# A change to a kernel

A Trainium2 kernel in raw Bass. Each change is traced through the code before it is run; then its result is given, and at the end why.

## The inputs

The reference program's inputs, by name, type and shape:

~~~text
L0_attn_a_hidden_states: float32 [8, 1024, 128]
L0_attn_a_conv_w: float32 [128, 4]
L0_attn_a_Wq: float32 [128, 64]
L0_attn_a_Wk: float32 [128, 64]
L0_attn_a_Wv: float32 [128, 128]
L0_attn_a_Wb: float32 [128, 4]
L0_attn_a_Wg: float32 [128, 128]
L0_attn_a_norm_w: float32 [32]
L0_attn_a_Wo: float32 [128, 128]
L0_attn_b_W_rkv: float32 [128, 384]
L0_attn_b_b_rkv: float32 [384]
L0_attn_b_W_o: float32 [128, 128]
L0_attn_b_b_o: float32 [128]
L0_attn_b_nu_log: float32 [128]
L0_attn_b_gamma_log: float32 [128]
L0_ffn_router_w: float32 [8, 128]
L0_ffn_w_fc: float32 [8, 128, 512]
L0_ffn_b_fc: float32 [8, 512]
L0_ffn_w_proj: float32 [8, 512, 128]
L0_ffn_b_proj: float32 [8, 128]
~~~

## The kernel

This version passes the check below. Parts that the changes do not touch are left out, as marked.

~~~python
from contextlib import ExitStack
# ... lines 2 to 7 stand in the diff
AXX = mybir.AxisListType.X
P = 128
D = 128
HEADS = 4
DK = 16
DKP = 32
DV = 32
RH = DV + DK
C = 32
Q = P // C
SUB = 16
# ... lines 19 to 22 left out
def bc(ap, axis, n):
    v = ap.unsqueeze(axis)
    shape = list(v.shape)
    shape[axis] = n
    return v.to_broadcast(shape)
class Chain:
    def __init__(self, eng, sem):
        self.eng, self.sem, self.base, self.k = eng, sem, 0, 0
    def mark(self, ins):
        ins.then_inc(self.sem, 1)
        self.k += 1
    def link(self, ins):
        self.mark(ins)
# ... lines 36 to 43 stand in the diff
        self.base, self.k = self.done + n * self.per, 0
def hybrid_kernel(nc, ap, out, phases=4):
    B, L, _ = ap["hidden"].shape
    NB = B * L // P
    BPB = L // P
    E, _, HID = ap["w_fc"].shape
    HC = HID // P
    GB = 4
    GT = GB * P
    NG = NB // GB
    GPB = BPB // GB
    assert GPB == 2
    NPROJ = 2 * HEADS * DK + 2 * HEADS * DV + HEADS
# ... lines 57 to 64 stand in the diff
        x = sb("x", [NB, D])
        ident = sb("ident", [P])
        bd32 = sb("bd32", [P])
        m_gp = sb("m_gp", [2, C])
        neg_half = sb("neg_half", [NB])
        e_col = sb("e_col", [1])
        iota8 = sb("iota8", [E])
# ... lines 72 to 74 left out
        wo = sb("wo", [D])
        normw = sb("normw", [DV])
        w_rkv = sb("w_rkv", [3 * D])
        b_rkv = sb("b_rkv", [3])
        w_o = sb("w_o", [D])
        bo_row = sb("bo_row", [D])
        nu_col = sb("nu_col", [1])
        ga_col = sb("ga_col", [1])
        lam = sb("lam", [4])
        router = sb("router", [P])
        routerT = sb("routerT", [E])
        bfc_rows = sb("bfc_rows", [P])
# ... lines 87 to 93 stand in the diff
        unused = sb("unused", [1])
# ... lines 95 to 144 stand in the diff
        idxf = sb("idxf", [GB, 8])
        dlt = sb("dlt", [GB])
        tnh = sb("tnh", [GB])
# ... lines 148 to 166 stand in the diff
                SEMS[name] = sem(name)
            return SEMS[name]
        block = ctx.enter_context(nc.Block())
        out_v = out.rearrange("b (n p) c -> p (b n) c", p=P)
        x_v = ap["hidden"].rearrange("b (n p) c -> b p n c", p=P)
# ... lines 172 to 175 left out
        T_POST = 2 * (NCH // 2) + 2
        SLOTS = 2 * NCH + 14
        BK_S, BK_U, BK_O, BK_P = 4, 5, 6, 7
        def spread(act, ring, src, count):
            for q in range(Q):
# ... lines 181 to 187 stand in the diff
            kw = HEADS * DK
            vw = HEADS * DV
            loads = [
                (conv_w[:, :], ap["conv_w"]),
                (w_all[:, 0:kw], ap["Wk"]), (w_all[:, kw:2 * kw], ap["Wq"]),
                (w_all[:, V0:V0 + vw], ap["Wv"]), (w_all[:, G0:G0 + vw], ap["Wg"]),
                (w_all[:, B0:NPROJ], ap["Wb"]), (wo[:, :], ap["Wo"]),
                (normw[:, :], ap["norm_w"].partition_broadcast(P)),
                (w_rkv[:, :], ap["W_rkv"]), (b_rkv[:, :], ap["b_rkv"].rearrange("(t p) -> p t", p=P)),
                (w_o[:, :], ap["W_o"]), (bo_row[0:1, :], ap["b_o"].rearrange("(a n) -> a n", a=1)),
                (nu_col[:, :], ap["nu_log"].rearrange("(p a) -> p a", a=1)),
# ... lines 199 to 205 stand in the diff
                for dst, src in loads:
                    sp.dma_start(dst, src).then_inc(s("w_in"), 16)
            sp.wait_ge(s("x_in"), 16)
            for b in range(1, B):
                sp.dma_start(x[:, b * BPB:(b + 1) * BPB, :], x_v[b]).then_inc(s("x_in"), 16)
# ... lines 211 to 217 stand in the diff
                sp.wait_ge(s("experts_in"), 32)
                with sp.Fori(0, NG) as g:
                    sp.dma_start(out_v[:, bass.ds(g * GB, GB), :], x[:, bass.ds(g * GB, GB), :]).then_inc(s("stored"), 16)
            sp.wait_ge(s("stored"), 16 * NG)
        @block.gpsimd
        def _(pool):
            ch = Chain(pool, s("pool_chain"))
            pool.memset(ident[:, :], 0.0)
# ... lines 226 to 228 left out
            pool.memset(yT[:, 0:3], 0.0)
            pool.memset(kn[:, :, :, :], 0.0)
            pool.memset(qn[:, :, :, :], 0.0)
            pool.memset(wp[:, :, :, :], 0.0)
            pool.memset(t_p[:, :, :], 0.0)
            pool.memset(m_gp[:, :, :], 1.0)
            for v in (t_bd, g_bd, p_bd):
                pool.memset(v[:, :, :, :], 0.0)
            ch.link(pool.memset(bd32[:, :], 1.0))
            pool.affine_select(out=ident[:, :], in_=ident[:, :], compare_op=ALU.not_equal, fill=1.0,
                               base=0, pattern=[[-1, P]], channel_multiplier=1)
            t_diag = t_p[:, :, :]
            pool.affine_select(out=t_diag, in_=t_diag, compare_op=ALU.not_equal, fill=1.0,
                               base=0, pattern=[[1, C], [-1, C]], channel_multiplier=0)
# ... lines 243 to 245 left out
            ch.link(pool.affine_select(out=quad, in_=quad, compare_op=ALU.is_ge, fill=0.0,
                                       base=0, pattern=[[-C, Q], [0, C]], channel_multiplier=1))
            ch.link(pool.affine_select(out=quad, in_=quad, compare_op=ALU.is_ge, fill=0.0,
                                       base=C - 1, pattern=[[C, Q], [0, C]], channel_multiplier=-1))
            for q in range(Q):
                r = slice(C * q, C * q + C)
                pool.affine_select(out=m_gp[r, 0, :], in_=m_gp[r, 0, :], compare_op=ALU.is_ge, fill=0.0,
                                   base=SUB - 1, pattern=[[0, C]], channel_multiplier=-1)
                ins = pool.affine_select(out=m_gp[r, 1, :], in_=m_gp[r, 1, :], compare_op=ALU.is_ge, fill=0.0,
                                         base=0, pattern=[[1, C]], channel_multiplier=-1)
            ch.link(ins)
            pool.memset(m_gp[:, 0, 0:SUB], 0.0).then_inc(s("consts"), 1)
            pool.wait_ge(s("w_in"), 16 * N_W)
# ... lines 259 to 264 left out
            pool.tensor_scalar(half_br[:, :], b_rkv[:, 0:1], 0.5, None, ALU.mult).then_inc(s("lam_ready"), 1)
# ... lines 266 to 296 left out
            def moe_pool(m):
                with pool.Fori(0, NG) as g:
                    pool.wait_ge(s(f"moe{m}_var"), g + 1)
                    pool.tensor_tensor(rstd[:, 0:GB], rstd[:, 0:GB], neg_half[:, 0:GB], ALU.pow)\
                        .then_inc(s(f"moe{m}_rstd"), 1)
# ... lines 302 to 310 left out
        def _(ve):
# ... lines 312 to 314 left out
            def variances(n0, nb, var_sem):
                for j in range(nb):
                    ins = ve.bn_stats(stats[:, j, :], x[:, bass.ds(n0 + j, 1), :].rearrange("p a c -> p (a c)"))
                ch.link(ins)
                carry_wait()
                for j in range(nb):
                    ins = ve.bn_aggr(mv[:, j, :], stats[:, j, :])
                ch.link(ins)
                ve.tensor_scalar(rstd[:, 0:nb], mv[:, 0:nb, 1], LN_EPS, None, ALU.add).then_inc(s(var_sem), 1)
            def normalise(n0, nb, rstd_sem, rstd_at, y_sem):
                ve.wait_ge(s(rstd_sem), rstd_at)
                for j in range(nb):
                    ve.tensor_scalar(y[:, j, :], x[:, bass.ds(n0 + j, 1), :].rearrange("p a c -> p (a c)"),
                                     mv[:, j, 0:1], rstd[:, j:j + 1], ALU.subtract, ALU.mult).then_inc(s(y_sem), 1)
            ve.wait_ge(s("consts"), 1)
            ve.wait_ge(s("w_in"), 16 * N_W)
            def front(b, t):
# ... lines 332 to 337 left out
                if 0 <= half < GPB:
                    ve.wait_ge(s("d_yT"), b * GPB + GPB)
                    for k in (2 * tap, 2 * tap + 1):
# ... lines 341 to 343 left out
                        else:
                            ins = ve.scalar_tensor_tensor(cv[:, half, :], src, conv_w[:, k:k + 1], cv[:, half, :],
# ... lines 346 to 350 left out
                if t == T_NORM:
# ... lines 352 to 355 left out
                    ve.tensor_scalar(ss[:, :, :], ss[:, :, :], NORM_MIN_SQ, None, ALU.max).then_inc(s("d_ss"), 1)
# ... lines 357 to 362 left out
                if t == T_NORM + 2:
                    ve.wait_ge(s("d_rn"), b + 1)
                    for dst, c0, h0 in ((kn, 0, 0), (qn, HEADS * DK, HEADS)):
                        ve.tensor_tensor(dst[:, :, :, 0:DK],
                                         kqv[:, :, c0:c0 + HEADS * DK].rearrange("p n (h d) -> p n h d", d=DK),
                                         bc(rn[:, :, h0:h0 + HEADS], 3, DK), ALU.mult).then_inc(s("d_kn"), 1)
                if t == T_NORM + 3:
                    ve.wait_ge(s("d_kn"), 2 * b + 2)
                    ve.tensor_tensor(R[:, :, :, DV:RH], kn[:, :, :, 0:DK], bc(beta[:, :, :], 3, DK),
                                     ALU.mult).then_inc(s("d_R"), 1)
                n = t - T_GRAM
                if 0 <= n < BPB:
                    ve.wait_ge(s("d_gram"), b * BPB + n + 1)
                    ve.tensor_tensor(n_c[:, n], ps[:, 0:HEADS, 0:C], bc(nbeta[:, n, :], 2, C), ALU.mult)
                    ve.tensor_tensor(gp[:, n].rearrange("p h z i -> p h (z i)"), ps[:, 0:HEADS, 0:2 * C],
                                     bc(m_gp[:, :, :].rearrange("p z i -> p (z i)"), 1, HEADS),
                                     ALU.mult).then_inc(s("d_gp"), 1)
# ... lines 380 to 387 left out
                if i == SUB:
                    ve.transpose(t_c[:, :, :, :].rearrange("p n h i -> p i (n h)"), t_p[:, :, :]).then_inc(s("d_inv"), 1)
                n = t - T_APPLY - 1
                if 0 <= n < BPB:
                    ve.wait_ge(s("d_z"), b * BPB + n + 1)
                    ve.tensor_tensor(zv[:, n % 2], ps[:, 1, 0:HEADS * RH].rearrange("p (h d) -> p h d", h=HEADS),
                                     bc(beta[:, n, :], 2, RH), ALU.mult).then_inc(s("d_zv"), 1)
                n = t - T_APPLY - 2
                if 0 <= n < BPB:
# ... lines 397 to 400 left out
                    ve.tensor_tensor(wp[:, n, :, 0:DK], yv[:, n % 2, :, DV:RH], w_ps[:, :, DV:RH],
                                     ALU.subtract).then_inc(s("d_uw"), 1)
            def chain(b, t):
                c = t // 2
                if t == 0:
                    ve.memset(S[:, 0, :], 0.0).then_inc(s("d_S"), 1)
                    ve.wait_ge(s("d_hand_pool"), b + 1)
                    ve.wait_ge(s("d_hand_act"), b + 1)
                if c < NCH and t % 2 == 0:
# ... lines 410 to 414 left out
                    ve.tensor_tensor(u[r, n % 2, :], c_ub[r, n, :], ps[r, BK_U, 0:P], ALU.subtract).then_inc(s("d_u"), 1)
                if c + 1 < NCH and t % 2 == 1:
                    ve.wait_ge(s("d_ku"), b * (NCH - 1) + c + 1)
                    if c + 1 >= NS:
                        ve.wait_ge(s("d_o"), b * BPB + (c + 1 - NS) // Q + 1)
                    ve.tensor_tensor(S[:, (c + 1) % NS, :], ps[:, BK_S, 0:P], bd32[:, :], ALU.mult).then_inc(s("d_S"), 1)
                for half, t0 in enumerate((T_POST, 2 * NCH + 2)):
# ... lines 422 to 431 left out
                    if t == t0 + 2:
                        ch.link(ve.tensor_tensor(gs4, gs4, bc(normw[:, :], 1, GB * HEADS), ALU.mult))
                    if t == t0 + 3:
                        ch.link(ve.tensor_tensor(c_gs[:, blocks, :], c_gs[:, blocks, :], o[:, blocks, :], ALU.mult))
                    if t == t0 + 4:
                        ve.wait_ge(s("d_ro"), b * GPB + half + 1)
                        ve.tensor_tensor(o[:, blocks, :].rearrange("p n (h d) -> p (n h) d", d=DV), gs4,
                                         bc(ro[:, half], 2, DV), ALU.mult).then_inc(s("d_og"), 1)
                    if t == t0 + 9:
                        ve.wait_ge(s("d_out"), b * GPB + half + 1)
                        xg = x[:, bass.ds(b * BPB + half * GB, GB), :]
                        ve.tensor_tensor(xg, xg, ps[:, BK_P, :].rearrange("p (n c) -> p n c", n=GB), ALU.add)\
# ... lines 444 to 446 left out
            with ve.Fori(0, B - 1) as i:
                ch.enter(i, 2 + 2 * 3 + 2 + 1 + 1 + (SUB - 1) * 2 + 2 * 4)
                for t in range(SLOTS):
                    chain(i, t)
                    front(i + 1, t)
                ch.leave(B - 1)
            for t in range(SLOTS):
# ... lines 454 to 465 stand in the diff
                        ins = ve.max(top[:, j, :], lg[:, j, :])
                    ch.link(ins)
                    carry_wait()
# ... lines 469 to 512 stand in the diff
            if phases >= 3:
                kk, kv, u1, u2, rr = l_k, l_kv, l_u1, l_u2, l_r
                with ve.Fori(0, B) as b:
                    ch.enter(b, 2 + 7)
                    variances(b * BPB, BPB, "l_var")
                    normalise(b * BPB, BPB, "l_rstd", b + 1, "l_y")
                    for half in range(GPB):
                        ve.wait_ge(s("l_k"), b * GPB + half + 1)
                        hs = slice(half * GT, half * GT + GT)
                        ins = ve.scalar_tensor_tensor(kv[:, hs], ps[:, 4 + 3 * half, :], b_rkv[:, 2:3], kk[:, hs],
                                                      ALU.add, ALU.mult)
                    ch.link(ins)
                    decay = lam[:, 0:1].to_broadcast([P, L])
                    ve.tensor_tensor_scan(u1, decay, kv, 0.0, ALU.mult, ALU.add)
                    ch.link(ve.tensor_tensor_scan(u2, decay, kk, 0.0, ALU.mult, ALU.add))
                    ve.scalar_tensor_tensor(u1, kv, lam[:, 1:2], u1, ALU.mult, ALU.add)
                    ch.link(ve.scalar_tensor_tensor(u2, kk, lam[:, 1:2], u2, ALU.mult, ALU.add))
                    ch.link(ve.tensor_scalar(u2, u2, 1e-6, None, ALU.add))
                    ch.link(ve.reciprocal(u2, u2))
                    ch.link(ve.tensor_tensor(u1, u1, u2, ALU.mult))
                    ch.link(ve.tensor_scalar(rr, rr, 0.5, 0.5, ALU.mult, ALU.add))
                    ve.tensor_tensor(u1, u1, rr, ALU.mult).then_inc(s("l_xT"), 1)
# ... lines 535 to 541 left out
                ve.sem_inc(s("phase_done"), 1)
# ... lines 543 to 545 left out
        def _(act):
            act.dma_start(w_fc[:, :, :], ap["w_fc"].rearrange("e c h -> c e h")).then_inc(s("experts_in"), 16)
            act.dma_start(w_pr[:, :, :], ap["w_proj"].rearrange("e (c p) n -> p (e c) n", p=P))\
                .then_inc(s("experts_in"), 16)
            act.wait_ge(s("setup_T"), 1)
            act.copy(routerT[:, :], ps[:, 0, 0:E])
            act.copy(bfcT[:, :], ps[:, 0, 128:128 + E * HC]).then_inc(s("setup_sb"), 1)
            def front(b, t):
                if t == T_T:
                    for half in range(GPB):
                        act.wait_ge(s("d_T"), b * GPB + half + 1)
                        act.copy(yT[:, 3 + half * GT:3 + (half + 1) * GT], ps[:, half, :]).then_inc(s("d_yT"), 1)
                for half in range(GPB):
                    if t == T_CONV + 2 * half + 2:
                        act.wait_ge(s("d_conv"), b * GPB + half + 1)
                        act.activation(hT[:, half * GT:(half + 1) * GT], cv[:, half, :], ACT.Silu).then_inc(s("d_h"), 1)
                n = t - T_PROJ
                if 0 <= n < BPB:
# ... lines 564 to 566 left out
                    act.activation(gs[:, n, :], ps[:, n % 4, G0:B0], ACT.Silu).then_inc(s("d_kqv"), 1)
# ... lines 568 to 577 left out
                if NR <= n < BPB:
                    act.wait_ge(s("d_z"), b * BPB + n - NR + 1)
# ... lines 580 to 585 left out
                if NR <= n < BPB:
                    act.wait_ge(s("d_w"), b * BPB + n - NR + 1)
# ... lines 588 to 600 left out
            def chain(b, t):
                if t == 0:
# ... lines 603 to 605 left out
                    act.copy(c_gs[:, :, :], gs[:, :, :]).then_inc(s("d_hand_act"), 1)
                    act.wait_ge(s("d_hand_pool"), b + 1)
                    for n in range(2):
                        spread(act, p_bd[:, n], c_p[:, n], s("d_pbd"))
                n = t // (2 * Q) + 1
                if t % (2 * Q) == 0 and 2 <= n < BPB:
                    act.wait_ge(s("d_o"), b * BPB + n - 1)
                    spread(act, p_bd[:, n % 2], c_p[:, n], s("d_pbd"))
                n = t // (2 * Q) - 1
                if t % (2 * Q) == 0 and 0 <= n < BPB:
                    act.wait_ge(s("d_o"), b * BPB + n + 1)
                    act.copy(o[:, n, :], ps[:, BK_O, 0:P]).then_inc(s("d_osb"), 1)
                for half, t0 in enumerate((T_POST, 2 * NCH + 2)):
                    if t == t0 + 6:
                        act.wait_ge(s("d_oT"), b * GPB + half + 1)
                        act.copy(oT[:, :], ps[:, BK_P, :]).then_inc(s("d_oTs"), 1)
            for t in range(SLOTS):
                front(0, t)
            with act.Fori(0, B - 1) as i:
                for t in range(SLOTS):
                    chain(i, t)
                    front(i + 1, t)
# ... lines 628 to 659 stand in the diff
                act.sem_inc(s("l_xT"), 1)
# ... lines 661 to 667 stand in the diff
                        act.wait_ge(s("l_rkv"), b * GPB + half + 1)
                        act.activation(rr[:, hs], ps[:, 2 + 3 * half, :], ACT.Tanh, bias=half_br[:, :], scale=0.5)
                        act.activation(kk[:, hs], ps[:, 3 + 3 * half, :], ACT.Exp, bias=b_rkv[:, 1:2]).then_inc(s("l_k"), 1)
            if phases >= 4:
                moe_scalar(1)
        @block.tensor
        def _(pe):
            pe.wait_ge(s("consts"), 1)
            pe.wait_ge(s("w_in"), 16 * N_W)
            pe.transpose(ps[:, 0, 0:E], router[0:E, :], ident[0:E, 0:E])
            pe.transpose(ps[:, 0, 128:128 + E * HC], bfc_rows[0:E * HC, :], ident[0:E * HC, 0:E * HC])\
                .then_inc(s("setup_T"), 1)
            pe.wait_ge(s("setup_sb"), 1)
            def front(b, t):
                if t == T_T:
                    for n in range(BPB):
                        pe.wait_ge(s("d_y"), b * BPB + n + 1)
                        ins = pe.transpose(ps[:, n // GB, (n % GB) * P:(n % GB + 1) * P], y[:, n, :], ident[:, :])
# ... lines 686 to 753 left out
            def chain(b, t):
# ... lines 755 to 760 left out
                if c < NCH and t % 2 == 0:
# ... lines 762 to 768 left out
                    pe.matmul(ps[r, BK_O, 0:P], c_qT[:, n, r], S[:, c % NS, :], start=True, stop=False,
                              skip_group_check=True)
                if c < NCH and t % 2 == 1:
                    pe.wait_ge(s("d_u"), b * NCH + c + 1)
                    if c + 1 < NCH:
                        pe.matmul(ps[:, BK_S, 0:P], c_kn[r, n, :], u[r, n % 2, :],
                                  start=(c == 0), stop=True, skip_group_check=True).then_inc(s("d_ku"), 1)
                    if q == Q - 1:
                        pe.wait_ge(s("d_pbd"), b * BPB + n + 1)
                        for h in range(HEADS):
                            cols = slice(DV * h, DV * h + DV)
                            ins = pe.matmul(ps[:, BK_O, cols], p_bd[:, n % 2, h, :], u[:, n % 2, cols],
                                            start=False, stop=(h == HEADS - 1), skip_group_check=True)
                        ins.then_inc(s("d_o"), 1)
                for half, t0 in enumerate((T_POST, 2 * NCH + 2)):
                    if t == t0 + 6:
                        pe.wait_ge(s("d_og"), b * GPB + half + 1)
                        for j in range(GB):
                            ins = pe.transpose(ps[:, BK_P, j * P:(j + 1) * P], o[:, half * GB + j, :], ident[:, :])
                        ins.then_inc(s("d_oT"), 1)
                    if t == t0 + 8:
                        pe.wait_ge(s("d_oTs"), b * GPB + half + 1)
                        for j in range(GB):
                            ins = pe.matmul(ps[:, BK_P, j * P:(j + 1) * P], oT[:, j * P:(j + 1) * P], wo[:, :],
# ... lines 793 to 796 left out
            with pe.Fori(0, B - 1) as i:
                for t in range(SLOTS):
                    chain(i, t)
                    front(i + 1, t)
# ... lines 801 to 853 stand in the diff
            if phases >= 3:
                u1 = l_u1
                with pe.Fori(0, B) as b:
                    for half in range(GPB):
                        for j in range(GB):
                            pe.wait_ge(s("l_y"), b * BPB + half * GB + j + 1)
                            ins = pe.transpose(ps[:, half, j * P:(j + 1) * P], y[:, half * GB + j, :], ident[:, :])
                        ins.then_inc(s("l_T"), 1)
                    for half in range(GPB):
# ... lines 863 to 869 stand in the diff
                        for j in range(GB):
                            n = half * GB + j
                            cols = slice(j * D, (j + 1) * D)
                            pe.matmul(ps[:, half, cols], ones_row[0:1, :], bo_row[0:1, :], start=True, stop=False)
                            ins = pe.matmul(ps[:, half, cols], u1[:, n * P:(n + 1) * P], w_o[:, :], start=False, stop=True)
# ... lines 875 to 877 left out
_NAMES = {
# ... lines 879 to 883 left out
    "w_fc": "L0_ffn_w_fc", "b_fc": "L0_ffn_b_fc", "w_proj": "L0_ffn_w_proj", "b_proj": "L0_ffn_b_proj",
# ... lines 885 to 900 left out
~~~

## The check

Each version is built for the chip and then run in the instruction-level simulator with its race detector on. The run must end, and the outputs must be finite and agree with the reference within bounds. A version can fail by a data race, a semaphore race, a deadlock, NaN or inf, wrong values, a read of memory that it has not written, or a refusal by the build. The simulator fills memory that was never written with NaN and refuses most reads of bytes that still belong to an earlier tile.

## Change 1, to the kernel above

~~~diff
--- before.py
+++ after.py
@@ -2,6 +2,7 @@
 import concourse.bass as bass
 from concourse import mybir
 F32 = mybir.dt.float32
+F32R = mybir.dt.float32r
 U32 = mybir.dt.uint32
 ALU = mybir.AluOpType
 ACT = mybir.ActivationFunctionType
@@ -36,8 +37,8 @@
         self.wait()
     def wait(self):
         self.eng.wait_ge(self.sem, self.base + self.k)
-    def enter(self, i, per):
-        self.done, self.per, self.k = self.base + self.k, per, 0
+    def enter(self, i, per, first=0):
+        self.done, self.per, self.k = self.base + self.k - first * per, per, 0
         self.base = i * per + self.done
     def leave(self, n):
         assert self.k == self.per, f"{self.k} links in the body, {self.per} stated"
@@ -57,8 +58,11 @@
     KQ, V0, G0, B0 = 2 * HEADS * DK, 2 * HEADS * DK, 2 * HEADS * DK + HEADS * DV, NPROJ - HEADS
     ctx = ExitStack()
     with ctx:
+        delta_ctx = ExitStack()
         def sb(name, shape, dt=F32):
             return ctx.enter_context(nc.sbuf_tensor(name, [P] + shape, dt))
+        def sb1(name, shape, dt=F32):
+            return delta_ctx.enter_context(nc.sbuf_tensor(name, [P] + shape, dt))
         def sem(name):
             return ctx.enter_context(nc.semaphore(name))
         ps = ctx.enter_context(nc.psum_tensor("ps", [P, 8, 512], F32))
@@ -87,7 +91,7 @@
         bfcT = sb("bfcT", [E * HC])
         w_fc = sb("w_fc", [E, HID])
         w_pr = sb("w_pr", [E * HC, D])
-        b_pr = sb("b_pr", [D])
+        b_pr2 = sb("b_pr2", [D])
         half_br = sb("half_br", [1])
         stats = sb("stats", [BPB, 6])
         mv = sb("mv", [BPB, 2])
@@ -95,50 +99,71 @@
         pool_unused = sb("pool_unused", [1])
         rstd = sb("rstd", [BPB])
         y = sb("y", [BPB, D])
-        yT = sb("yT", [3 + L])
-        cv = sb("cv", [2, GT])
-        hT = sb("hT", [L])
-        kqv = sb("kqv", [BPB, G0])
-        gs = sb("gs", [BPB, HEADS * DV])
-        th = sb("th", [BPB, HEADS])
-        beta = sb("beta", [BPB, HEADS])
-        nbeta = sb("nbeta", [BPB, HEADS])
-        sq = sb("sq", [BPB, P])
-        ss = sb("ss", [BPB, 2 * HEADS])
-        rn = sb("rn", [BPB, 2 * HEADS])
-        kn = sb("kn", [BPB, HEADS, DKP])
-        qn = sb("qn", [BPB, HEADS, DKP])
-        R = sb("R", [BPB, HEADS, RH])
-        kqT = sb("kqT", [BPB, 2, P])
+        yT = sb1("yT", [3 + L])
+        cv = sb1("cv", [2, GT])
+        hT = sb1("hT", [L])
+        kqv = sb1("kqv", [BPB, G0])
+        gs = sb1("gs", [BPB, HEADS * DV])
+        th = sb1("th", [BPB, HEADS])
+        beta = sb1("beta", [BPB, HEADS])
+        nbeta = sb1("nbeta", [BPB, HEADS])
+        sq = sb1("sq", [BPB, P])
+        ss = sb1("ss", [BPB, 2 * HEADS])
+        rn = sb1("rn", [BPB, 2 * HEADS])
+        kn = sb1("kn", [BPB, HEADS, DKP])
+        qn = sb1("qn", [BPB, HEADS, DKP])
+        R = sb1("R", [BPB, HEADS, RH])
+        kqT = sb1("kqT", [BPB, 2, P])
         gp = kqv[:, :, :].rearrange("p n (h z i) -> p n h z i", h=HEADS, z=2)
-        n_c = sb("n_c", [BPB, HEADS, C])
+        n_c = sb1("n_c", [BPB, HEADS, C])
         n_p = sq[:, :, :].rearrange("p n (a i) -> p (n a) i", i=C)
-        t_p = sb("t_p", [C, C])
-        prod = sb("prod", [2, SUB, SUB])
+        t_p = sb1("t_p", [C, C])
+        prod = sb1("prod", [2, SUB, SUB])
         t_c = n_c
         NR = 4
-        t_bd = sb("t_bd", [NR, HEADS, P])
-        g_bd = sb("g_bd", [NR, HEADS, P])
-        yv = sb("yv", [2, HEADS, RH])
-        zv = sb("zv", [2, HEADS, RH])
+        t_bd = sb1("t_bd", [NR, HEADS, P])
+        g_bd = sb1("g_bd", [NR, HEADS, P])
+        yv = sb1("yv", [2, HEADS, RH])
+        zv = sb1("zv", [2, HEADS, RH])
         ub = y
-        wp = sb("wp", [BPB, HEADS, DKP])
+        wp = sb1("wp", [BPB, HEADS, DKP])
         wT = hT[:, :].rearrange("p (n c) -> p n c", c=P)
-        c_kn = sb("c_kn", [BPB, P])
-        c_qT = sb("c_qT", [BPB, P])
-        c_wT = sb("c_wT", [BPB, P])
-        c_ub = sb("c_ub", [BPB, HEADS * DV])
-        c_p = sb("c_p", [BPB, HEADS, C])
-        c_gs = sb("c_gs", [BPB, HEADS * DV])
-        p_bd = sb("p_bd", [2, HEADS, P])
-        u = sb("u", [2, HEADS * DV])
+        c_kn = sb1("c_kn", [BPB, P])
+        c_qT = sb1("c_qT", [BPB, P])
+        c_wT = sb1("c_wT", [BPB, P])
+        c_ub = sb1("c_ub", [BPB, HEADS * DV])
+        c_p = sb1("c_p", [BPB, HEADS, C])
+        c_gs = sb1("c_gs", [BPB, HEADS * DV])
+        p_bd = sb1("p_bd", [2, HEADS, P])
+        u = sb1("u", [2, HEADS * DV])
         NS = 8
-        S = sb("S", [NS, HEADS * DV])
-        o = sb("o", [BPB, HEADS * DV])
-        osq = sb("osq", [GB, P])
-        ro = sb("ro", [2, GB * HEADS])
-        oT = sb("oT", [GT])
-        yTg = yT[:, 0:GT]
+        S = sb1("S", [NS, HEADS * DV])
+        o = sb1("o", [BPB, HEADS * DV])
+        osq = sb1("osq", [GB, P])
+        ro = sb1("ro", [2, GB * HEADS])
+        oT = sb1("oT", [GT])
+        def diagonal_blocks(t, i, what):
+            start, dims = {
+                "lm -> ml": (0, [[1, i], [C, i]]),
+                "row": (i, [[C, i]]),
+                "row out": (C * i, [[1, i]]),
+            }[what]
+            return bass.AP(tensor=t[:, :, :].tensor, offset=t[:, :, :].offset + start,
+                           ap=[list(t[:, :, :].ap[0]), [SUB * C + SUB, 2]] + dims)
+        delta_ctx.close()
+        wfh = sb("wfh", [E, HID], F32R)
+        wfl = sb("wfl", [E, HID], F32R)
+        wph = sb("wph", [E * HC, D], F32R)
+        wpl = sb("wpl", [E * HC, D], F32R)
+        yTf = sb("yTf", [GT])
+        yTh = sb("yTh", [GT], F32R)
+        yTl = sb("yTl", [GT], F32R)
+        hidf = sb("hidf", [HC, GT])
+        hidh = sb("hidh", [2, HC, GT], F32R)
+        hidl = sb("hidl", [2, HC, GT], F32R)
+        wb = sb("wb", [2, GT])
+        scaled = sb("scaled", [GT])
+        acc = sb("acc", [GT])
         lg = sb("lg", [GB, E])
         top = sb("top", [GB, 8])
         idx = sb("idx", [GB, 8], U32)
@@ -148,19 +173,13 @@
         w12 = sb("w12", [2, GB])
         oh = sb("oh", [2, GB, E])
         comb = sb("comb", [GB, E])
-        combT = hT[:, 0:GT]
-        hid = [[v[:, :, :, :].rearrange("p a h c -> p (a h c)")[:, k * GT:(k + 1) * GT] for k in range(HC)]
-               for v in (t_bd, g_bd)]
-        def diagonal_blocks(t, i, what):
-            start, dims = {
-                "lm -> ml": (0, [[1, i], [C, i]]),
-                "row": (i, [[C, i]]),
-                "row out": (C * i, [[1, i]]),
-            }[what]
-            return bass.AP(tensor=t[:, :, :].tensor, offset=t[:, :, :].offset + start,
-                           ap=[list(t[:, :, :].ap[0]), [SUB * C + SUB, 2]] + dims)
-        l_k, l_kv, l_u2, l_u1, l_r = (v.rearrange("p a c -> p (a c)") for v in (
-            c_kn[:, :, :], c_qT[:, :, :], c_wT[:, :, :], c_ub[:, :, :], c_gs[:, :, :]))
+        comb2 = sb("comb2", [GB, 2 * E], F32R)
+        combT = sb("combT", [GT], F32R)
+        sel_col = sb("sel_col", [E])
+        sel = sb("sel", [E, P], F32R)
+        raw = [w[:, :, :].rearrange("p a c -> p (a c)")[:, k * L:(k + 1) * L] for w in (w_fc, w_pr)
+               for k in range(E * HID // L)]
+        l_yT, l_k, l_kv, l_u2, l_u1, l_r = raw[:6]
         SEMS = {}
         def s(name):
             if name not in SEMS:
@@ -181,7 +200,7 @@
                 r = slice(C * q, C * q + C)
                 ins = act.copy(ring[r, :, r], src[r, :, :])
             ins.then_inc(count, 1)
-        N_W = 17
+        N_W = 18
         @block.sync
         def _(sp):
             sp.dma_start(x[:, 0:BPB, :], x_v[0]).then_inc(s("x_in"), 16)
@@ -199,7 +218,7 @@
                 (ga_col[:, :], ap["gamma_log"].rearrange("(p a) -> p a", a=1)),
                 (router[0:E, :], ap["router_w"]),
                 (bfc_rows[0:E * HC, :], ap["b_fc"].rearrange("e (c p) -> (e c) p", p=P)),
-                (b_pr[0:E, :], ap["b_proj"]),
+                (b_pr2[0:E, :], ap["b_proj"]), (b_pr2[E:2 * E, :], ap["b_proj"]),
             ]
             assert len(loads) == N_W
             with nc.allow_non_contiguous_dma(reason="a few hundred 4-byte elements, once"):
@@ -211,7 +230,7 @@
                 sp.wait_ge(s("x_in"), 16 * (b + 1))
             if phases >= 4:
                 with sp.Fori(0, NG) as g:
-                    sp.wait_ge(s("moe1_done"), g + 1)
+                    sp.wait_ge(s("moe1_x"), g + 1)
                     sp.dma_start(out_v[:, bass.ds(g * GB, GB), :], x[:, bass.ds(g * GB, GB), :]).then_inc(s("stored"), 16)
             else:
                 sp.wait_ge(s("phase_done"), phases)
@@ -454,12 +473,22 @@
                 chain(B - 1, t)
             ve.wait_ge(s("d_x"), GPB * B)
             ve.sem_inc(s("phase_done"), 1)
+            def split_weights():
+                ch.link(ve.tensor_tensor(sel_col[0:2 * E, :], ident[0:2 * E, 0:E], ident[0:2 * E, E:2 * E], ALU.add))
+                ve.tensor_copy(sel[0:2 * E, :, :], bc(sel_col[0:2 * E, :], 2, P))
+                for e in range(E):
+                    ve.wait_ge(s("w_hi"), 2 * e + 1)
+                    ve.tensor_tensor(wfl[:, e, :], w_fc[:, e, :], wfh[:, e, :].bitcast(F32), ALU.subtract)\
+                        .then_inc(s("split"), 1)
+                    k = slice(e * HC, (e + 1) * HC)
+                    ve.wait_ge(s("w_hi"), 2 * e + 2)
+                    ve.tensor_tensor(wpl[:, k, :], w_pr[:, k, :], wph[:, k, :].bitcast(F32), ALU.subtract)\
+                        .then_inc(s("split"), 1)
             def moe_vector(m):
-                def ln(g):
-                    variances(g * GB, GB, f"moe{m}_var")
-                    normalise(g * GB, GB, f"moe{m}_rstd", g + 1, f"moe{m}_y")
+                def sm(name):
+                    return s(f"moe{m}_{name}")
                 def route(g):
-                    ve.wait_ge(s(f"moe{m}_lg"), g + 1)
+                    ve.wait_ge(sm("lg"), g + 1)
                     ch.link(ve.tensor_copy(lg[:, :, :], ps[:, 1, 0:GB * E].rearrange("p (n e) -> p n e", n=GB)))
                     carry_wait()
                     for j in range(GB):
@@ -469,44 +498,85 @@
                     for j in range(GB):
                         ins = ve.max_index(idx[:, j, :], top[:, j, :], lg[:, j, :])
                     ch.link(ve.tensor_tensor(dlt[:, :], top[:, :, 1], top[:, :, 0], ALU.subtract))
-                    ve.sem_inc(s(f"moe{m}_dlt"), 1)
+                    ve.sem_inc(sm("dlt"), 1)
                     ch.link(ve.tensor_copy(idxf[:, :, 0:2], idx[:, :, 0:2]))
                     for k in range(2):
                         ins = ve.tensor_tensor(oh[:, k], bc(iota8[:, :], 1, GB), bc(idxf[:, :, k], 2, E), ALU.is_equal)
                     ch.link(ins)
-                    ve.wait_ge(s(f"moe{m}_tanh"), g + 1)
+                    ve.wait_ge(sm("tanh"), g + 1)
                     ve.tensor_scalar(w12[:, 0, :], tnh[:, :], -0.5, 0.5, ALU.mult, ALU.add)
                     ch.link(ve.tensor_scalar(w12[:, 1, :], tnh[:, :], 0.5, 0.5, ALU.mult, ALU.add))
                     for k in range(2):
                         ins = ve.tensor_tensor(oh[:, k], oh[:, k], bc(w12[:, k, :], 2, E), ALU.mult)
                     ch.link(ins)
-                    ve.tensor_tensor(comb[:, :, :], oh[:, 0], oh[:, 1], ALU.add).then_inc(s(f"moe{m}_comb"), 1)
-                LINKS_ROUTE, LINKS_LN = 7, 2
-                def group(g, ahead):
-                    route(g)
+                    ch.link(ve.tensor_tensor(comb[:, :, :], oh[:, 0], oh[:, 1], ALU.add))
+                    ch.link(ve.tensor_copy(comb2[:, :, 0:E], comb[:, :, :]))
+                    ve.tensor_tensor(comb2[:, :, E:2 * E], comb[:, :, :], comb2[:, :, 0:E].bitcast(F32), ALU.subtract)\
+                        .then_inc(sm("comb"), 1)
+                LINKS_ROUTE, LINKS_LN = 9, 2
+                def tokens_low(g):
+                    ve.wait_ge(sm("yh"), g + 1)
+                    ve.tensor_tensor(yTl[:, :], yTf[:, :], yTh[:, :].bitcast(F32), ALU.subtract).then_inc(sm("yl"), 1)
+                def hidden_low(g, e, c):
+                    ve.wait_ge(sm("hid"), g * E * HC + e * HC + c + 1 + HC)
+                    ve.wait_ge(sm("pr"), g * E + e + 1)
+                    ve.tensor_tensor(hidl[:, e % 2, c, :], hidf[:, c, :], hidh[:, e % 2, c, :].bitcast(F32),
+                                     ALU.subtract).then_inc(sm("lo"), 1)
+                def weigh(g, e):
+                    ve.wait_ge(sm("pr"), g * E + e + 3)
+                    ve.wait_ge(sm("wb"), g * E + e + 1)
+                    if e == 0:
+                        ve.wait_ge(sm("flush"), g)
+                    else:
+                        ve.wait_ge(sm("acc"), g * (E - 1) + max(e - 1, 0))
+                    ve.tensor_tensor(acc[:, :] if e == 0 else scaled[:, :], ps[:, 6, :], wb[:, e % 2, :], ALU.mult)\
+                        .then_inc(sm("mul"), 1)
+                def gather(g, e):
+                    ve.wait_ge(sm("mul"), g * E + e + 1)
+                    ve.wait_ge(sm("acc"), g * (E - 1) + e - 1)
+                    ve.tensor_tensor(acc[:, :], acc[:, :], scaled[:, :], ALU.add).then_inc(sm("acc"), 1)
+                def residual(g):
+                    ve.wait_ge(sm("flush"), g + 1)
                     xg = x[:, bass.ds(g * GB, GB), :]
-                    ve.wait_ge(s(f"moe{m}_bias"), g + 1)
                     ve.tensor_tensor(xg, xg, ps[:, 0, :].rearrange("p (n c) -> p n c", n=GB), ALU.add)\
-                        .then_inc(s(f"moe{m}_acc"), 1)
+                        .then_inc(sm("x"), 1)
+                def group(g, first=False, last=False):
+                    for c in range(HC):
+                        hidden_low(g, 0, c)
+                    if not first:
+                        residual(g - 1)
                     for e in range(E):
-                        ve.wait_ge(s(f"moe{m}_pr"), g * E + e + 3)
-                        ve.wait_ge(s(f"moe{m}_acc"), g * (E + 1) + e + 3)
-                        for j in range(GB):
-                            xb = x[:, bass.ds(g * GB + j, 1), :].rearrange("p a c -> p (a c)")
-                            ins = ve.scalar_tensor_tensor(xb, ps[:, 6 + e % 2, j * D:(j + 1) * D],
-                                                          comb[:, j, e:e + 1], xb, ALU.mult, ALU.add)
-                        ins.then_inc(s(f"moe{m}_acc"), 1)
-                        if e == 3 and ahead:
-                            ln(g + 1)
-                    ve.wait_ge(s(f"moe{m}_acc"), (g + 1) * (E + 1) + 2)
-                    ve.sem_inc(s(f"moe{m}_done"), 1)
-                ve.sem_inc(s(f"moe{m}_acc"), 2)
-                ln(0)
-                with ve.Fori(0, NG - 1) as g:
-                    ch.enter(g, LINKS_ROUTE + LINKS_LN)
-                    group(g, True)
+                        if e + 1 < E:
+                            hidden_low(g, e + 1, 0)
+                        if e >= 2:
+                            gather(g, e - 1)
+                        if e + 1 < E:
+                            for c in range(1, HC):
+                                hidden_low(g, e + 1, c)
+                        if e == 0 and not last:
+                            variances((g + 1) * GB, GB, f"moe{m}_var")
+                        if e == 1 and not last:
+                            normalise((g + 1) * GB, GB, f"moe{m}_rstd", g + 2, f"moe{m}_y")
+                        if e == 5 and not last:
+                            route(g + 1)
+                        if e == 7 and not last:
+                            tokens_low(g + 1)
+                        weigh(g, e)
+                    gather(g, E - 1)
+                variances(0, GB, f"moe{m}_var")
+                normalise(0, GB, f"moe{m}_rstd", 1, f"moe{m}_y")
+                if m == 0:
+                    split_weights()
+                tokens_low(0)
+                route(0)
+                group(0, first=True)
+                with ve.Fori(1, NG - 1) as g:
+                    ch.enter(g, LINKS_ROUTE + LINKS_LN, first=1)
+                    group(g)
                     ch.leave(NG - 1)
-                group(NG - 1, False)
+                group(NG - 1, last=True)
+                residual(NG - 1)
+                ve.wait_ge(sm("x"), NG)
                 ve.sem_inc(s("phase_done"), 1)
             if phases >= 2:
                 moe_vector(0)
@@ -628,32 +698,61 @@
             for t in range(SLOTS):
                 chain(B - 1, t)
             def moe_scalar(m):
-                def evac_y(g):
-                    act.wait_ge(s(f"moe{m}_T"), g + 1)
-                    act.copy(yTg, ps[:, 0, :]).then_inc(s(f"moe{m}_yT"), 1)
-                def group(g, ahead):
+                def sm(name):
+                    return s(f"moe{m}_{name}")
+                def tokens(g):
+                    act.wait_ge(sm("T"), g + 1)
+                    act.copy(yTf[:, :], ps[:, 0, :]).then_inc(sm("yf"), 1)
+                def tokens_high(g):
+                    act.wait_ge(sm("yf"), g + 1)
+                    act.copy(yTh[:, :], yTf[:, :]).then_inc(sm("yh"), 1)
+                def weights(g):
+                    act.wait_ge(sm("cT"), g + 1)
+                    act.copy(combT[0:2 * E, :], ps[0:2 * E, 1, :]).then_inc(sm("cTs"), 1)
+                def order(g):
+                    act.wait_ge(sm("dlt"), g + 1)
+                    act.activation(tnh[:, :], dlt[:, :], ACT.Tanh, scale=0.5).then_inc(sm("tanh"), 1)
+                def group(g, first=False, last=False):
                     for e in range(E):
                         for c in range(HC):
-                            act.wait_ge(s(f"moe{m}_fc"), g * E * HC + e * HC + c + 1)
+                            act.wait_ge(sm("fc"), g * E * HC + e * HC + c + 1)
+                            act.wait_ge(sm("lo"), g * E * HC + e * HC + c + 1)
+                            b_col = bfcT[:, e * HC + c:e * HC + c + 1]
+                            act.activation(hidf[:, c, :], ps[:, 2 + c, :], ACT.Gelu_apprx_tanh, bias=b_col)
                             if c == 0:
-                                act.wait_ge(s(f"moe{m}_pr"), g * E + e + 1)
-                            act.activation(hid[e % 2][c], ps[:, 2 + c, :], ACT.Gelu_apprx_tanh,
-                                           bias=bfcT[:, e * HC + c:e * HC + c + 1]).then_inc(s(f"moe{m}_hid"), 1)
-                        if e == 0:
-                            act.wait_ge(s(f"moe{m}_dlt"), g + 1)
-                            act.activation(tnh[:, :], dlt[:, :], ACT.Tanh, scale=0.5).then_inc(s(f"moe{m}_tanh"), 1)
-                        if e == 1:
-                            act.wait_ge(s(f"moe{m}_cT"), g + 1)
-                            act.copy(combT[0:E, :], ps[0:E, 0, :]).then_inc(s(f"moe{m}_cTs"), 1)
-                    if ahead:
-                        evac_y(g + 1)
-                act.sem_inc(s(f"moe{m}_hid"), HC)
-                evac_y(0)
-                with act.Fori(0, NG - 1) as g:
-                    group(g, True)
-                group(NG - 1, False)
+                                act.wait_ge(sm("pr"), g * E + e + 1)
+                            act.activation(hidh[:, e % 2, c, :], ps[:, 2 + c, :], ACT.Gelu_apprx_tanh, bias=b_col)\
+                                .then_inc(sm("hid"), 1)
+                        act.wait_ge(sm("w"), g * E + e + 1)
+                        if not (first and e == 0):
+                            act.wait_ge(sm("mul"), g * E + e - 1)
+                        act.copy(wb[:, e % 2, :], ps[:, 7, :]).then_inc(sm("wb"), 1)
+                        if e == 3 and not last:
+                            tokens(g + 1)
+                        if e == 6 and not last:
+                            order(g + 1)
+                    if not last:
+                        tokens_high(g + 1)
+                        weights(g + 1)
+                act.sem_inc(sm("hid"), HC)
+                act.sem_inc(sm("lo"), HC)
+                act.sem_inc(sm("pr"), 2)
+                if m == 0:
+                    for e in range(E):
+                        act.copy(wfh[:, e, :], w_fc[:, e, :]).then_inc(s("w_hi"), 1)
+                        k = slice(e * HC, (e + 1) * HC)
+                        act.copy(wph[:, k, :], w_pr[:, k, :]).then_inc(s("w_hi"), 1)
+                tokens(0)
+                tokens_high(0)
+                order(0)
+                weights(0)
+                group(0, first=True)
+                with act.Fori(1, NG - 1) as g:
+                    group(g)
+                group(NG - 1, last=True)
             if phases >= 2:
                 act.wait_ge(s("phase_done"), 1)
+                act.wait_ge(s("experts_in"), 32)
                 moe_scalar(0)
             if phases >= 3:
                 kk, rr = l_k, l_r
@@ -661,7 +760,7 @@
                 with act.Fori(0, B) as b:
                     for half in range(GPB):
                         act.wait_ge(s("l_T"), b * GPB + half + 1)
-                        act.copy(yT[:, half * GT:(half + 1) * GT], ps[:, half, :]).then_inc(s("l_yT"), 1)
+                        act.copy(l_yT[:, half * GT:(half + 1) * GT], ps[:, half, :]).then_inc(s("l_yT"), 1)
                     act.wait_ge(s("l_xT"), b + 1)
                     for half in range(GPB):
                         hs = slice(half * GT, half * GT + GT)
@@ -801,53 +900,95 @@
             for t in range(SLOTS):
                 chain(B - 1, t)
             def moe_tensor(m):
+                def sm(name):
+                    return s(f"moe{m}_{name}")
                 def turn(g):
                     for j in range(GB):
-                        pe.wait_ge(s(f"moe{m}_y"), g * GB + j + 1)
+                        pe.wait_ge(sm("y"), g * GB + j + 1)
                         ins = pe.transpose(ps[:, 0, j * P:(j + 1) * P], y[:, j, :], ident[:, :])
-                    ins.then_inc(s(f"moe{m}_T"), 1)
+                    ins.then_inc(sm("T"), 1)
+                def logits(g):
+                    pe.wait_ge(sm("yf"), g + 1)
+                    for j in range(GB):
+                        ins = pe.matmul(ps[:, 1, j * E:(j + 1) * E], yTf[:, j * P:(j + 1) * P], routerT[:, :],
+                                        start=True, stop=True)
+                    ins.then_inc(sm("lg"), 1)
+                def turn_weights(g):
+                    pe.wait_ge(sm("comb"), g + 1)
+                    for j in range(GB):
+                        ins = pe.transpose(ps[0:2 * E, 1, j * P:(j + 1) * P], comb2[:, j, :].bitcast(F32), ident[:, :])
+                    ins.then_inc(sm("cT"), 1)
                 def up(g, e):
+                    if e == 0:
+                        pe.wait_ge(sm("yl"), g + 1)
+                    if m == 0:
+                        pe.wait_ge(s("split"), 2 * e + 1)
                     for c in range(HC):
-                        pe.wait_ge(s(f"moe{m}_hid"), g * E * HC + e * HC + c + 1)
-                        pe.matmul(ps[:, 2 + c, :], w_fc[:, e, c * P:(c + 1) * P], yTg, start=True, stop=True)\
-                            .then_inc(s(f"moe{m}_fc"), 1)
+                        pe.wait_ge(sm("hid"), g * E * HC + e * HC + c + 1)
+                        cols = slice(c * P, (c + 1) * P)
+                        pe.matmul(ps[:, 2 + c, :], wfh[:, e, cols], yTh[:, :], start=True, stop=False)
+                        pe.matmul(ps[:, 2 + c, :], wfh[:, e, cols], yTl[:, :], start=False, stop=False)
+                        pe.matmul(ps[:, 2 + c, :], wfl[:, e, cols], yTh[:, :], start=False, stop=True)\
+                            .then_inc(sm("fc"), 1)
+                def weight(g, e):
+                    if e == 0:
+                        pe.wait_ge(sm("cTs"), g + 1)
+                    pe.wait_ge(sm("wb"), g * E + e)
+                    pe.matmul(ps[:, 7, :], sel[0:2 * E, e, :], combT[0:2 * E, :], start=True, stop=True)\
+                        .then_inc(sm("w"), 1)
                 def down(g, e):
-                    pe.wait_ge(s(f"moe{m}_hid"), g * E * HC + (e + 1) * HC + HC)
-                    pe.wait_ge(s(f"moe{m}_acc"), g * (E + 1) + (e + 1 if e < 2 else e + 2))
+                    if m == 0:
+                        pe.wait_ge(s("split"), 2 * e + 2)
+                    pe.wait_ge(sm("mul"), g * E + e)
+                    for c in range(HC):
+                        pe.wait_ge(sm("lo"), g * E * HC + e * HC + c + 1 + HC)
+                        k = e * HC + c
+                        pe.matmul(ps[:, 6, :], wph[:, k, :], hidh[:, e % 2, c, :], start=(c == 0), stop=False)
+                        pe.matmul(ps[:, 6, :], wph[:, k, :], hidl[:, e % 2, c, :], start=False, stop=False)
+                        ins = pe.matmul(ps[:, 6, :], wpl[:, k, :], hidh[:, e % 2, c, :], start=False, stop=(c == HC - 1))
+                    ins.then_inc(sm("pr"), 1)
+                def bias(g):
                     for j in range(GB):
-                        for c in range(HC):
-                            ins = pe.matmul(ps[:, 6 + e % 2, j * D:(j + 1) * D], hid[e % 2][c][:, j * P:(j + 1) * P],
-                                            w_pr[:, e * HC + c, :], start=(c == 0), stop=(c == HC - 1))
-                    ins.then_inc(s(f"moe{m}_pr"), 1)
-                def group(g, ahead):
-                    pe.wait_ge(s(f"moe{m}_yT"), g + 1)
+                        pe.matmul(ps[:, 0, j * D:(j + 1) * D], combT[0:2 * E, j * P:(j + 1) * P].bitcast(F32),
+                                  b_pr2[0:2 * E, :], start=(j == 0), stop=False, skip_group_check=True)
+                def flush(g):
+                    pe.wait_ge(sm("acc"), (g + 1) * (E - 1))
                     for j in range(GB):
-                        ins = pe.matmul(ps[:, 1, j * E:(j + 1) * E], yTg[:, j * P:(j + 1) * P], routerT[:, :],
-                                        start=True, stop=True)
-                    ins.then_inc(s(f"moe{m}_lg"), 1)
+                        ins = pe.matmul(ps[:, 0, j * D:(j + 1) * D], acc[:, j * P:(j + 1) * P], ident[:, :],
+                                        start=False, stop=True, skip_group_check=True)
+                    ins.then_inc(sm("flush"), 1)
+                def group(g, first=False, last=False):
                     up(g, 0)
+                    if not first:
+                        flush(g - 1)
                     for e in range(E):
+                        weight(g, e)
                         if e + 1 < E:
                             up(g, e + 1)
-                        if e == 0:
-                            pe.wait_ge(s(f"moe{m}_comb"), g + 1)
-                            for j in range(GB):
-                                ins = pe.transpose(ps[0:E, 0, j * P:(j + 1) * P], comb[:, j, :], ident[:, :])
-                            ins.then_inc(s(f"moe{m}_cT"), 1)
-                        if e == 1:
-                            pe.wait_ge(s(f"moe{m}_cTs"), g + 1)
-                            for j in range(GB):
-                                ins = pe.matmul(ps[:, 0, j * D:(j + 1) * D], combT[0:E, j * P:(j + 1) * P], b_pr[0:E, :],
-                                                start=True, stop=True)
-                            ins.then_inc(s(f"moe{m}_bias"), 1)
-                        if e == 5 and ahead:
+                        if e == 2 and not last:
+                            if not first:
+                                pe.wait_ge(sm("x"), g)
                             turn(g + 1)
+                        if e == 4 and not last:
+                            logits(g + 1)
+                        if e == 6:
+                            if last:
+                                pe.wait_ge(sm("x"), g)
+                            else:
+                                pe.wait_ge(sm("yf"), g + 2)
+                            bias(g)
+                        if e == E - 1 and not last:
+                            turn_weights(g + 1)
                         down(g, e)
-                pe.sem_inc(s(f"moe{m}_pr"), 2)
+                    if last:
+                        flush(g)
                 turn(0)
-                with pe.Fori(0, NG - 1) as g:
-                    group(g, True)
-                group(NG - 1, False)
+                logits(0)
+                turn_weights(0)
+                group(0, first=True)
+                with pe.Fori(1, NG - 1) as g:
+                    group(g)
+                group(NG - 1, last=True)
             if phases >= 2:
                 pe.wait_ge(s("experts_in"), 32)
                 moe_tensor(0)
@@ -863,7 +1004,7 @@
                         pe.wait_ge(s("l_yT"), b * GPB + half + 1)
                         for t in range(3):
                             ins = pe.matmul(ps[:, 2 + 3 * half + t, :], w_rkv[:, t * D:(t + 1) * D],
-                                            yT[:, half * GT:(half + 1) * GT], start=True, stop=True)
+                                            l_yT[:, half * GT:(half + 1) * GT], start=True, stop=True)
                         ins.then_inc(s("l_rkv"), 1)
                     pe.wait_ge(s("l_xT"), b + 2)
                     for half in range(GPB):
~~~

### Trace

1. Hunks in order.
 - An F32R name is added, and `enter` gains `first`.
 - Phase-1 buffers move to `sb1`, and `delta_ctx.close()` lets new tiles (`wfh`..`sel`) reuse their bytes.
 - `b_pr` becomes `b_pr2` with two copies, and `N_W` becomes 18.
 - The `l_*` views move onto `w_fc`/`w_pr` through `raw`.
 - The store waits on `moe1_x`.
 - Vector gains `split_weights`, `hidden_low`, `weigh`, `gather` and `residual`. Scalar gains hi copies, a second Gelu and `wb`.
 - Tensor uses three-term F32R matmuls, bank 7 for weights, bank 6 for the down product, bank 0 for turn/bias/flush and bank 1 for logits/weights.

2. Space. With `E`=8 and `HC`=4, the delta tiles sum to 32003 words. The router tiles that stood on top of them took about 240 more, giving 32243. The new set is 16384 (weights) + 1536 (tokens) + 10240 (hidden) + 2048 (`wb`, `scaled`, `acc`) + about 1850 (rest), near 32058. The peak does not grow. No `sb` call stands between the `sb1` calls, so the frees are stack-like.

3. Reuse of bytes: does phase 1 still touch them when `act.copy(wfh...)` runs? Scalar waits `phase_done` >= 1, raised after `ve.wait_ge(s("d_x"), GPB * B)`. The last `d_x` depends on `d_out`, whose matmul reads `oT`; that depends on `oTs`, `oT`, `og` and `ro`. Scalar's last phase-1 copy is `oT` itself. The left-out Pool lines are only visible through the counts Vector waits on, such as `d_ro`. Vector's own first write there (`sel_col`) also follows `d_x`. The printed edges close it.

4. Chain arithmetic. Before the loop the total is T. `enter(g, 11, first=1)` gives done = T-11 and base at g=1 of T. `leave(NG-1)` gives T-11+(NG-1)*11 = T+(NG-2)*11, the NG-2 trips of `Fori(1, NG-1)`. Links in `route`: lg, max, dlt, idxf, oh, w12, oh product, comb, comb2 high = 9; `variances` has 2. The assertion holds.

5. Hidden ring. `hid` and `lo` start at 4 and `pr` at 2.
 - At g=0,e=0,c=0 Scalar waits `fc`>=1, `lo`>=1, `pr`>=1; seeds meet the last two.
 - At e=2: `pr`>=3 means down(0,0) has finished with `hidh[0]`; `lo`>=9+c means hidden_low(0,1,c) has read `hidf[c]`.
 - `hidden_low` waits `hid` >= e*4+c+5, exactly that Gelu, and `pr` >= e+1, which is down(e-2), so `hidl` is free.
 - `up(e,c)` waits `hid` >= e*4+c+1, so both Gelu reads of bank 2+c are over.
 - The seeds are from Scalar before any `hid` increment that lets Vector or Tensor add, so the increments are ordered.

6. Banks 6 and 7. `down(g,e)` waits `mul` >= 8g+e, which is weigh(g,e-1) having read bank 6. `weigh` waits `pr` >= 8g+e+3, that down. `weight` waits `wb` >= 8g+e, the previous copy out of bank 7. The `wb[e%2]` copy waits `mul` >= 8g+e-1, weigh(e-2); at g=1,e=0 that is 7, weigh(0,6). All single-buffer hazards are covered.

7. `acc` and `scaled`. gather(g,e) raises `acc` to 7g+e. weigh(g,3) waits 7g+2, so gather(2) has read `scaled`; weigh(g,1) waits 7g, gather(g-1,7). weigh(g,0) waits `flush` >= g, so the transposing flush has read `acc`. gather(1) waits `mul` >= 8g+2, covering both products.

8. Bank 0. Could turn(g+1) overwrite the sum that residual(g-1) reads? Tensor waits `x` >= g first, and residual(g-1) is increment g. Bias(g) waits `yf` >= g+2, so Scalar has copied the turned tokens; the last group waits `x` >= g instead. Bias starts only at j=0: by the Trainium skill's PSUM page `first_mm` clears the bits of the whole bank in the written quadrants, so j=1..3 overwrite and set bits, and the four flush matmuls with `start=False` add. Nothing else writes bank 0 between them.

9. Bank 1 and routing. logits(g+1) at e=4 follows weight(g,0), which waited `cTs` >= g+1, the read of the old transposes. `turn_weights` waits `comb`, after Vector copied `lg`. `combT` is rewritten after `cT` of g+1, which follows weight(g,7) and bias(g) on Tensor; the skill's tensor page says matmuls complete in program order. All 16 partitions and 512 columns are written.

10. Token tiles. `tokens_high(g+1)` runs after Scalar waited `fc` of (g,7,3), so up(g,7) has read `yTh` and `yTl`; `tokens_low(g+1)` waits `yh`. `tokens(g+1)` at e=3 overwrites `yTf` after `fc` of group g, whose `up` waited `yl`. `normalise(g+1)` rewrites `y` after route(g) waited `lg`, behind turn(g).

11. Deadlock question: Vector in route(g+1) at e=5 waits `tanh` >= g+2 while weigh(g,5) is still unissued. Scalar reaches `order` after wb(6), needing `mul` >= 8g+5, which is weigh(4), issued; `pr` >= 8g+7, down(4); `lo` for (5,c), issued; and w(6). Tensor gets to weight(6) after down(5), which needs `mul` >= 8g+5 and lo(5), both present. `order` then needs `dlt`, raised before the tanh wait. At e=7 Vector waits `yh` before weigh(7): Scalar needs `mul` >= 8g+6 for wb(7), weigh(5), and w(7), which precedes `turn_weights`. No cycle.

12. Group boundary. Tensor: up(g,0), then flush(g-1) waiting `acc` >= 7g, which gather(g-1,7) gives. Vector: hidden_low(g,0), then residual waiting `flush` >= g. Gelu(g,0) needs only `fc`, lo(g-1,7) and down(g-1,6). Startup: w_hi copies, turn(0), tokens, logits, order and turn_weights follow in compatible orders.

13. Values. `sel` has ones at rows e and e+8; `combT` holds high and low parts, so bank 7 is their sum. `b_pr2` holds the bias in both halves. The down output is [D, tokens], and `acc` times `ident` restores tokens by D. F32R operands are all written as F32R tiles by Scalar or Vector; subtractions bitcast the high part. `sel` carries no increment, but a later Vector instruction raises `split` before `up(0,0)`, and the Vector queue is strict FIFO per the skill.

14. Phase 3 views. `raw` gives eight 1024-word pieces, six used. The originals are last read by the split, long before `l_T`; `moe_tensor(1)` reads only the split tiles. `moe1_x` is raised by the write the store sends.

15. Weighing. No fault was found. The riskiest new access is bank 0 shared by turn, bias, flush and residual, closed by `pe.wait_ge(sm("x"), g)` and the `yf` wait. What remains is builder treatment of F32R and of closed tensors. The forecast is a pass.

Verdict before the run: it passes the check (chance of passing: 82 in 100).

### Result

The version passed the check.

## Why change 1 passed

A near version was refused by the build:

~~~text
AssertionError: ran out of SBUF while allocating tensor l_kv (dt.float32[128, 1024]); need 4096B, have 1728B (base=227616, top=229344)
  line 1029, in kernel: hybrid_kernel(nc, aps, out, PHASES)
  line 179, in hybrid_kernel: l_yT, l_k, l_kv, l_u2, l_u1, l_r = (sb(n, [L]) for n in ("l_yT", "l_k", "l_kv", "l_u2", "l_u1", "l_r"))
  line 179, in <genexpr>: l_yT, l_k, l_kv, l_u2, l_u1, l_r = (sb(n, [L]) for n in ("l_yT", "l_k", "l_kv", "l_u2", "l_u1", "l_r"))
  line 63, in sb: return ctx.enter_context(nc.sbuf_tensor(name, [P] + shape, dt))
~~~

From that version to this one (the hunks that bear on the fault; 5 others are left out):

~~~diff
--- before.py
+++ after.py
@@ -522,9 +525,10 @@
                 def weigh(g, e):
                     ve.wait_ge(sm("pr"), g * E + e + 3)
+                    ve.wait_ge(sm("wb"), g * E + e + 1)
                     if e == 0:
                         ve.wait_ge(sm("flush"), g)
                     else:
                         ve.wait_ge(sm("acc"), g * (E - 1) + max(e - 1, 0))
-                    ve.tensor_tensor(acc[:, :] if e == 0 else scaled[:, :], ps[:, 6, :], ps[:, 7, :], ALU.mult)\
+                    ve.tensor_tensor(acc[:, :] if e == 0 else scaled[:, :], ps[:, 6, :], wb[:, e % 2, :], ALU.mult)\
                         .then_inc(sm("mul"), 1)
                 def gather(g, e):
@@ -926,9 +934,11 @@
                     if e == 0:
                         pe.wait_ge(sm("cTs"), g + 1)
-                    pe.wait_ge(sm("mul"), g * E + e)
-                    pe.matmul(ps[:, 7, :], sel[0:2 * E, e, :], combT[0:2 * E, :], start=True, stop=True)
+                    pe.wait_ge(sm("wb"), g * E + e)
+                    pe.matmul(ps[:, 7, :], sel[0:2 * E, e, :], combT[0:2 * E, :], start=True, stop=True)\
+                        .then_inc(sm("w"), 1)
                 def down(g, e):
                     if m == 0:
                         pe.wait_ge(s("split"), 2 * e + 2)
+                    pe.wait_ge(sm("mul"), g * E + e)
                     for c in range(HC):
                         pe.wait_ge(sm("lo"), g * E * HC + e * HC + c + 1 + HC)
@@ -941,5 +951,5 @@
                     for j in range(GB):
                         pe.matmul(ps[:, 0, j * D:(j + 1) * D], combT[0:2 * E, j * P:(j + 1) * P].bitcast(F32),
-                                  b_pr2[0:2 * E, :], start=True, stop=False, skip_group_check=True)
+                                  b_pr2[0:2 * E, :], start=(j == 0), stop=False, skip_group_check=True)
                 def flush(g):
                     pe.wait_ge(sm("acc"), (g + 1) * (E - 1))
~~~

The place most likely to break was SBUF space. The near version gave each of the six phase-3 rows its own 4096 B tile and was refused at `l_kv`: `need 4096B, have 1728B (base=227616, top=229344)`. Two rows were already placed, so the other tiles ended at 219424, and all six would have reached 244000, which is 14656 B over the top.

The passing version takes the rows as views: `l_yT, l_k, l_kv, l_u2, l_u1, l_r = raw[:6]`, over `w_fc` and `w_pr`. They add no bytes. Even with the new 4096 B `wb`, the end is 223520, leaving 5824 B. The rule comes from the message.

The views are sound because `split_weights` is the last reader of both weights, it runs only `if m == 0:`, and the Scalar high copies precede it through `w_hi`. Its Vector work comes before `l_T`, and of the expert weights `moe_tensor(1)` reads only `wfh`, `wfl`, `wph` and `wpl`.

The near version also multiplied `ps[:, 6, :]` by `ps[:, 7, :]`, where a skill page says a second PSUM input reads as zeros. Its bias matmuls used `start=True` for each `j`, and each such start clears the bank's bits, so later flush writes would overwrite the bias of the first three slices. The refusal came first, so both are not run. `wb` and `start=(j == 0)` avoid them.

The trace in hindsight. The forecast was right. Step 2 decided the space (32003 words recounts exactly, and the new set is 32056 beside the stated "near 32058"), and step 14 decided the views. Step 6 followed `wb` only for ordering and did not name the rule of one PSUM input per Vector instruction. Step 3 rests partly on left-out Pool and Scalar lines, as it half says, and steps 2 and 5 to 14 take `E` = 8 and `HC` = 4, which fit the banks and the `l_kv` shape. The pass settles, for the build and simulator, step 15's doubts about F32R operands and closed tensors. Nothing is settled about the chip.

To carry over. When a change adds tiles and moves others onto freed or borrowed bytes, add the peak in bytes. Then find the last reader of every borrowed buffer, including readers in a later repetition of the phase.
